# A change to a kernel

A Trainium2 kernel in raw Bass. Each change is traced through the code before it is run; then its result is given, and at the end why.

## The inputs

From the reference program:

~~~python
kernel_name = 'mk_gnn_resnorm_d1_gnn_r8_0dd9b1'
_drawn_inputs = setup_inputs
def setup_inputs(seed: int=0):
    np.random.seed(seed)
    _w = jnp.asarray
    def _rec_inputs():
        import jax
        import jax.numpy as jnp
        _gk = jax.random.key(seed)
        x = -0.000202 + 1 * jax.random.normal(jax.random.fold_in(_gk, 1), (12500, 128), jnp.float32)
        _s = jax.random.randint(jax.random.fold_in(_gk, 2), (100000,), 0, 12500, jnp.int32)
        _d = jax.random.randint(jax.random.fold_in(_gk, 3), (100000,), 0, 12500, jnp.int32)
        _loop = jnp.arange(12500, dtype=jnp.int32)
        src = jnp.concatenate([_s, _d, _loop])
        dst = jnp.concatenate([_d, _s, _loop])
        _o = jnp.argsort(dst, stable=True)
        src = src[_o]
        dst = dst[_o]
        edge_attr_128 = -5.16925e-05 + 1.00005 * jax.random.normal(jax.random.fold_in(_gk, 11), (212500, 128), jnp.float32)
        return (x, src, dst, edge_attr_128)
    x, src, dst, edge_attr_128 = _rec_inputs()
    def _L0_gnn_setup():
        import jax, jax.numpy as jnp
        import numpy as np
        N, E, D = (6250, 100000, 128)
        LN_EPS = 1e-05
        key = jax.random.key(seed)
        ks = jax.random.split(key, 8)
        x = jax.random.normal(ks[0], (N, D), dtype=jnp.float32)
        edge_index = jax.random.randint(ks[1], (2, E), 0, N, dtype=jnp.int64)
        edge_attr = jax.random.normal(ks[2], (E, D), dtype=jnp.float32)
        s_msg = 1.0 / np.sqrt(2 * D)
        s_upd = 1.0 / np.sqrt(2 * D)
        W_msg = jax.random.uniform(ks[3], (2 * D, D), jnp.float32, -s_msg, s_msg)
        b_msg = jax.random.uniform(ks[4], (D,), jnp.float32, -s_msg, s_msg)
        W_upd = jax.random.uniform(ks[5], (2 * D, D), jnp.float32, -s_upd, s_upd)
        b_upd = jax.random.uniform(ks[6], (D,), jnp.float32, -s_upd, s_upd)
        gamma = jnp.ones((D,), jnp.float32)
        beta = jnp.zeros((D,), jnp.float32)
        return {'x': x, 'edge_index': edge_index, 'edge_attr': edge_attr, 'W_msg': W_msg, 'b_msg': b_msg, 'W_upd': W_upd, 'b_upd': b_upd, 'gamma': gamma, 'beta': beta}
    _L0_gnn_all = _L0_gnn_setup()
    _L0_gnn_in = {k: v for k, v in _L0_gnn_all.items() if k in ('W_msg', 'b_msg', 'W_upd', 'b_upd', 'gamma', 'beta')}
    del _L0_gnn_all
    return {'x': x, 'src': src, 'dst': dst, 'edge_attr_128': edge_attr_128, 'L0_gnn_W_msg': _L0_gnn_in['W_msg'], 'L0_gnn_b_msg': _L0_gnn_in['b_msg'], 'L0_gnn_W_upd': _L0_gnn_in['W_upd'], 'L0_gnn_b_upd': _L0_gnn_in['b_upd'], 'L0_gnn_gamma': _L0_gnn_in['gamma'], 'L0_gnn_beta': _L0_gnn_in['beta']}
def setup_inputs(seed=0):
    import zlib
    import numpy as np
    out = dict(_drawn_inputs(seed))
    spreads = {'L0_gnn_gamma': (1.0, 0.2), 'L0_gnn_beta': (0.0, 0.1)}
    factors = {'L0_gnn_b_msg': 6.934}
    for name, (base, spread) in spreads.items():
        noise = np.random.default_rng([zlib.crc32(name.encode()), seed]).standard_normal(out[name].shape)
        drawn = base * np.exp(spread * noise) if base else spread * noise
        out[name] = jnp.asarray(drawn.astype(out[name].dtype))
    for name, factor in factors.items():
        out[name] = (out[name] * factor).astype(out[name].dtype)
    return out
~~~

## The kernel

This version passes the check below. Parts that the changes do not touch are left out, as marked.

~~~python
from contextlib import ExitStack
import concourse.bass as bass
from concourse import mybir
P = 128
TILES = 16
GROUP = 4
GROUPS = TILES // GROUP
BLOCK = TILES * P
RING = 2 * GROUPS
# ... lines 10 to 15 stand in the diff
F32 = mybir.dt.float32
I32 = mybir.dt.int32
U32 = mybir.dt.uint32
BF16 = mybir.dt.bfloat16
AX = mybir.AxisListType
def sizes(n_nodes, n_edges):
    blocks = -(-n_edges // (2 * BLOCK)) * 2
    node_tile = min(P, n_nodes // blocks)
    tiles = -(-n_nodes // node_tile)
    per_pass = WIDE * YRING
    columns = -(-(n_nodes + P) // per_pass) * per_pass
    window = -(-(3 * GROUP * P * n_nodes) // (2 * n_edges) // 16) * 16
    return blocks, node_tile, tiles, columns, max(16, min(window, P))
def graph_layer(nc, xT, x_rows, edgesT, src_tiles, dst_tiles, dst_rows, w_msg, b_msg, w_upd, b_upd, gamma, beta,
# ... lines 30 to 36 stand in the diff
    y_dram = nc.dram_tensor("y_rows", [COLS, F], F32).ap()
    spans_dram = nc.dram_tensor("spans_of_blocks", [NB, 2 * GROUPS], I32).ap()
    with ExitStack() as ctx:
        def sb(name, shape, dt=F32):
            return ctx.enter_context(nc.sbuf_tensor(name, shape, dt))
        def sem(name):
            return ctx.enter_context(nc.semaphore(name))
        acc = sb("acc", [P, 2, COLS])
        edge_buf = sb("edge_buf", [P, 2, BLOCK])
        rows = sb("rows", [P, RING, GROUP * F])
        msg = sb("msg", [P, GROUPS, GROUP * F])
        onehot = sb("onehot", [P, GROUPS, GROUP, WINDOW])
        src_idx = sb("src_idx", [P, NB + 2, TILES], I32)
        gather_idx = sb("gather_idx", [P, 2, TILES], I32)
        dst_idx = sb("dst_idx", [P, NB, TILES], I32)
        dst_rel = sb("dst_rel", [P, NB, GROUPS, GROUP])
        spans = sb("spans", [P, NB, 2 * GROUPS], I32)
        iota_i = sb("iota_i", [P, WIDE], I32)
        iota_f = sb("iota_f", [P, WIDE])
        wm = sb("wm", [P, 2, F])
        wu = sb("wu", [P, 2, F])
        bias_msg = sb("bias_msg", [P, F])
        bias_upd = sb("bias_upd", [P, F])
        gamma_b = sb("gamma_b", [P, F])
        beta_b = sb("beta_b", [P, F])
        ones = sb("ones", [P, P], BF16)
        least = sb("least", [P, GROUPS])
        most = sb("most", [P, GROUPS])
        done_nodes = sb("done_nodes", [P, 1], I32)
        done_f = sb("done_f", [P, 1])
        late = sb("late", [P, GROUPS])
        wide = sb("wide", [P, GROUPS])
# ... lines 69 to 96 stand in the diff
        spans_in = sem("spans_in")
        xt_in = [sem(f"xt_in{k}") for k in range(YRING)]
        y_stored = [sem(f"y_stored{k}") for k in range(YRING)]
        y_product = sem("y_product")
# ... lines 101 to 107 stand in the diff
        z_ready = sem("z_ready")
        onehot_ready = sem("onehot_ready")
        added = [sem(f"added{k}") for k in range(RING)]
        relu_done = sem("relu_done")
# ... lines 112 to 118 stand in the diff
        sqrt_done = sem("sqrt_done")
        out_stored = [sem(f"out_stored{k}") for k in range(2)]
        g_start = sem("g_start")
        g_edges_in = sem("g_edges_in")
        g_idx = sem("g_idx")
        g_gathered = sem("g_gathered")
# ... lines 125 to 129 left out
        g_used = sem("g_used")
        g_stats = [sem(f"g_stats{k}") for k in range(2)]
        g_acc = sem("g_acc")
# ... lines 133 to 198 stand in the diff
                    sp.wait_ge(g_start, 1)
                    sp.wait_ge(g_z, GROUPS * b)
                    sp.dma_start(edge_buf[:, 0, :], edgesT[b, :, :]).then_inc(g_edges_in, 16)
                with sp.Fori(0, NTILES) as t:
                    node_load(sp, t, 0, g_node_in)
                    sp.wait_ge(upd_step, STEPS * (t + UPDATES + 1))
                    node_store(sp, t, 0, g_stored)
                sp.wait_ge(g_stored, 16 * NTILES)
            with sp.Else():
# ... lines 208 to 224 stand in the diff
                    act.wait_ge(added[GROUPS * half + s], i + 1)
# ... lines 226 to 240 stand in the diff
                with act.Fori(0, NB) as b:
                    for s in range(GROUPS):
                        act.wait_ge(g_added, GROUPS * b + s + 1)
                        act.activation(msg[:, s, :], msg[:, s, :], ACT.Relu).then_inc(g_relu, 1)
                with act.Fori(0, NTILES) as t:
                    square_root(t + UPDATES, 0)
                    square_root(t + UPDATES, 1)
            with act.Else():
                act.nop()
        @block.gpsimd
        def _(pool):
            pool.iota(iota_i[:, :], [[1, WIDE]], base=0, channel_multiplier=0).then_inc(const_made, 1)
# ... lines 253 to 284 stand in the diff
                with pool.Fori(1, NB + 1) as n:
                    pool.wait_ge(y_stored[0], 16 * (YGROUPS // YRING))
# ... lines 287 to 293 stand in the diff
        def _(pe):
            pe.wait_ge(consts_in, 32)
            with pe.Fori(0, YGROUPS // YRING) as i:
                for k in range(YRING):
                    g = YRING * i + k
                    pe.wait_ge(xt_in[k], 16 * (i + 1))
                    pe.wait_ge(y_ready, YRING * i)
                    for j in range(GROUP):
# ... lines 302 to 315 stand in the diff
                    pe.matmul(bank_sum, msg[:, s, j * F:(j + 1) * F], hot[:, j, :],
                              start=(first and j == 0), stop=(final and j == GROUP - 1), skip_group_check=True)
                for j in range(GROUP):
                    last = pe.matmul(bank_count, ones[:, :], hot[:, j, :].bitcast(BF16)[:, 1::2],
                                     start=(first and j == 0), stop=(final and j == GROUP - 1), skip_group_check=True)
                return last
            def sum_group(group, s, peeled):
                bank = s % 2
                pe.wait_ge(relu_done, group + 1)
                pe.wait_ge(onehot_ready, group + 1)
                if not (peeled and group < 2):
# ... lines 327 to 337 stand in the diff
                    group = GROUPS * b + s
                    if s == 0:
# ... lines 340 to 358 stand in the diff
                    pe.wait_ge(g_edges_in, 16 * (b + 1))
                    for s in range(GROUPS):
                        pe.wait_ge(g_added, GROUPS * b)
                        edge_products(s, edge_buf[:, 0, :]).then_inc(g_z, 1)
                    with pe.Fori(0, NWIDE) as w:
                        pe.wait_ge(g_relu, GROUPS * (b + 1))
                        pe.wait_ge(g_acc, b * NWIDE + w)
                        for s in range(GROUPS):
                            pe.wait_ge(g_onehot, (b * NWIDE + w) * GROUPS + s + 1)
# ... lines 368 to 374 stand in the diff
        def _(dve):
            step = [0]
            def prepared(ins):
# ... lines 378 to 386 stand in the diff
                    dve.wait_ge(y_stored[k], 16 * i)
# ... lines 388 to 422 stand in the diff
                    dve.wait_ge(sums_ready, GROUPS * (b - 1) + s + 1)
                dve.tensor_tensor(onehot[:, s, :, :],
                                  iota_f[:, 0:WINDOW].unsqueeze(1).to_broadcast([P, GROUP, WINDOW]),
                                  dst_rel[:, b, s, :].unsqueeze(2).to_broadcast([P, GROUP, WINDOW]),
# ... lines 427 to 491 stand in the diff
                    make_onehot(i, half, s, peeled)
                    if s == 1 and not peeled:
                        dve.wait_ge(acc_done, GROUPS * b)
# ... lines 495 to 507 stand in the diff
                dve.tensor_copy(gather_idx[:, half, :], src_idx[:, b + 2, :]).then_inc(idx_ready[half], 1)
            run_block(0, 0, True)
            run_block(0, 1, True)
            with dve.Fori(1, NB // 2) as i:
                run_block(i, 0, False)
# ... lines 513 to 528 stand in the diff
                    dve.tensor_copy(gather_idx[:, 0, :], src_idx[:, b, :]).then_inc(g_idx, 1)
                    for s in range(GROUPS):
                        dve.wait_ge(g_z, GROUPS * b + s + 1)
                        dve.wait_ge(g_gathered, 16 * TILES * (b + 1))
                        dve.wait_ge(g_used, NWIDE * GROUPS * b)
                        dve.tensor_tensor(msg[:, s, :], zp[:, s, :], rows[:, s, :], ALU.add).then_inc(g_added, 1)
                    dve.tensor_copy(wide_dst[:, :], dst_idx[:, b, :]).then_inc(g_dst, 1)
                    with dve.Fori(0, NWIDE) as w:
                        dve.wait_ge(g_dst, b * (NWIDE + 1) + w + 1)
                        for s in range(GROUPS):
                            dve.wait_ge(g_used, (b * NWIDE + w) * GROUPS + s)
                            dve.tensor_tensor(wide_onehot,
                                              iota_f[:, :].unsqueeze(1).to_broadcast([P, GROUP, WIDE]),
                                              wide_dst[:, GROUP * s:GROUP * (s + 1)].unsqueeze(2)
                                              .to_broadcast([P, GROUP, WIDE]), ALU.is_equal).then_inc(g_onehot, 1)
                        dve.wait_ge(g_onehot, (b * NWIDE + w) * GROUPS + GROUPS)
                        dve.tensor_scalar(wide_dst[:, :], wide_dst[:, :], float(WIDE), None, ALU.subtract)\
                            .then_inc(g_dst, 1)
                        dve.wait_ge(g_used, (b * NWIDE + w) * GROUPS + GROUPS)
                        dve.wait_ge(g_acc, b * NWIDE + w)
                        dve.tensor_tensor(acc[:, :, bass.ds(w * WIDE, WIDE)], acc[:, :, bass.ds(w * WIDE, WIDE)],
                                          sums[:, :, :], ALU.add).then_inc(g_acc, 1)
# ... lines 551 to 560 stand in the diff
                dve.nop()
def kernel(x, src, dst, edge_attr_128, L0_gnn_W_msg, L0_gnn_b_msg, L0_gnn_W_upd, L0_gnn_b_upd, L0_gnn_gamma,
# ... lines 563 to 566 left out
    x, src, dst, edges = (np.asarray(a) for a in (x, src, dst, edge_attr_128))
    n, f = x.shape
    e = src.shape[0]
    NB, NT, NTILES, COLS, _ = sizes(n, e)
    xT = np.zeros((f, COLS), x.dtype)
    xT[:, :n] = x.T
    x_rows = np.zeros((NTILES * NT, f), x.dtype)
    x_rows[:n] = x
    edges_p = np.zeros((NB * BLOCK, f), edges.dtype)
    edges_p[:e] = edges
    src_p = np.zeros(((NB + 2) * BLOCK,), src.dtype)
    src_p[:e] = src
    dst_p = np.full((NB * BLOCK,), n, dst.dtype)
    dst_p[:e] = dst
    arrays = {
        "xT": xT,
        "x_rows": x_rows,
        "edgesT": np.ascontiguousarray(edges_p.reshape(NB, BLOCK, f).transpose(0, 2, 1)),
        "src_tiles": np.ascontiguousarray(src_p.reshape(NB + 2, TILES, P).transpose(2, 0, 1)),
        "dst_tiles": np.ascontiguousarray(dst_p.reshape(NB, TILES, P).transpose(2, 0, 1)),
        "dst_rows": dst_p.reshape(NB, BLOCK),
        "w_msg": np.asarray(L0_gnn_W_msg),
        "b_msg": np.asarray(L0_gnn_b_msg),
        "w_upd": np.asarray(L0_gnn_W_upd),
        "b_upd": np.asarray(L0_gnn_b_upd),
        "gamma": np.asarray(L0_gnn_gamma),
        "beta": np.asarray(L0_gnn_beta),
    }
    nc = bacc.Bacc("TRN2", target_bir_lowering=False, num_devices=1)
    args = [nc.dram_tensor(name, a.shape, mybir.dt.from_np(a.dtype), kind="ExternalInput").ap()
            for name, a in arrays.items()]
    out = nc.dram_tensor("out", (NTILES * NT, f), mybir.dt.float32, kind="ExternalOutput").ap()
# ... lines 599 to 601 left out
~~~

## The check

Each version is built for the chip and then run in the instruction-level simulator with its race detector on. The run must end, and the outputs must be finite and agree with the reference within bounds. A version can fail by a data race, a semaphore race, a deadlock, NaN or inf, wrong values, a read of memory that it has not written, or a refusal by the build. The simulator fills memory that was never written with NaN and refuses most reads of bytes that still belong to an earlier tile. The race detector takes semaphore waits and drains, with what follows from them, as order. Queue order serves between TensorE's matmuls and transposes, except in the row-tile case below; on another engine it does not order a compute instruction's write after an earlier compute instruction's read, whatever the distance. It also counts as data races, when nothing orders them, two engines on one PSUM bank and 32-partition quadrant, reads included; two matmuls from different row tiles of one tiling mode into one bank and quadrant; and two Pool instructions in which different Q7 cores both read or both write the same 16 partitions, the cores being counted from each operand's start partition. A wait on an engine's compute instruction covers its earlier compute instructions. Most reads of SBUF or PSUM bytes last written under another tensor's name are refused, padding included.

## Change 1, to the kernel above

~~~diff
--- before.py
+++ after.py
@@ -10,6 +10,7 @@
 LAG = 2
 WIDE = 512
 YRING = 5
+EARLY = RING
 EPS = 1e-5
 ALU = mybir.AluOpType
 ACT = mybir.ActivationFunctionType
@@ -30,7 +31,8 @@
                 out, n_nodes, n_edges):
     NB, NT, NTILES, COLS, WINDOW = sizes(n_nodes, n_edges)
     F = w_msg.shape[1]
-    assert F == P and NTILES > NB - LAG
+    REST = NTILES - (NB - LAG)
+    assert F == P and 0 < REST and REST * F <= 512 and COLS > 2 * YRING * WIDE
     NS = NB * GROUPS
     NWIDE = COLS // WIDE
     YGROUPS = COLS // WIDE
@@ -69,28 +71,38 @@
         found = sb("found", [P, 2 * GROUPS], I32)
         violation = sb("violation", [1, 1], I32)
         xT_buf = sb("xT_buf", [P, 2, NT])
-        x_buf = sb("x_buf", [P, 2, F])
+        x_buf = sb("x_buf", [P, 2, 1, F])
         meanT = sb("meanT", [P, NT])
         inv = sb("inv", [P, NT])
-        hid = sb("hid", [P, F])
-        xbeta = sb("xbeta", [P, F])
-        stats = sb("stats", [P, 2, 6])
-        moments = sb("moments", [P, 2, 2])
-        stdev = sb("stdev", [P, 2])
-        rstd = sb("rstd", [P, 2])
+        hid = sb("hid", [P, 1, F])
+        xbeta = sb("xbeta", [P, 1, F])
+        out_buf = sb("out_buf", [P, 2, 1, F])
+        stats = sb("stats", [P, 2, REST, 6])
+        moments = sb("moments", [P, 2, REST, 2])
+        stdev = sb("stdev", [P, 2, REST])
+        rstd = sb("rstd", [P, 2, REST])
         eps = sb("eps", [P, 1])
-        out_buf = sb("out_buf", [P, 2, F])
+        zeros = sb("zeros", [P, 1])
+        ident = sb("ident", [P, P])
         wide_dst = sb("wide_dst", [P, TILES])
-        xT_in = edge_buf[:, :, :].rearrange("p a b -> p (a b)")[:, 0:YRING * WIDE].rearrange("p (k n) -> p k n", k=YRING)
-        y_out = rows[:, 0:YRING, :]
+        dst_row = sb("dst_row", [P, BLOCK], I32)
+        STAGED = YRING * WIDE
+        xT_in = acc[:, 1, COLS - 2 * STAGED:COLS - STAGED].rearrange("p (k n) -> p k n", k=YRING)
+        y_out = acc[:, 1, COLS - STAGED:COLS].rearrange("p (k n) -> p k n", k=YRING)
         dst_f = msg[:, :, :].rearrange("p a b -> p (a b)")[0:NB, 0:BLOCK].rearrange("p (g e) -> p g e", g=GROUPS)
-        dst_row = sb("dst_row", [P, BLOCK], I32)
         wide_onehot = dst_row[:, :].bitcast(F32).rearrange("p (k n) -> p k n", k=GROUP)
+        last = dst_row[:, :].bitcast(F32)
+        RF, RN = REST * F, REST * NT
+        x_last, xbeta_last, hid_last = (last[:, k * RF:(k + 1) * RF].rearrange("p (t f) -> p t f", f=F) for k in range(3))
+        xT_last, inv_last = (last[:, 3 * RF + k * RN:3 * RF + (k + 1) * RN] for k in range(2))
+        ident_i = x_buf[:, 0, 0, :].bitcast(I32)
+        mean_last = iota_i[:, :].bitcast(F32)[:, 0:RN]
         banks = ctx.enter_context(nc.psum_tensor("banks", [P, 8, 512], F32))
         zp = banks[:, 0:4, :]
         sums = banks[:, 4:6, :]
         hp = banks[:, 6:8, :]
         consts_in = sem("consts_in")
+        first_in = sem("first_in")
         idx_in = sem("idx_in")
         dstrow_in = sem("dstrow_in")
         spans_out = sem("spans_out")
@@ -101,7 +113,9 @@
         y_ready = sem("y_ready")
         const_made = sem("const_made")
         prep = sem("prep")
-        idx_first = sem("idx_first")
+        acc_zeroed = sem("acc_zeroed")
+        turned = sem("turned")
+        turned_back = sem("turned_back")
         idx_ready = [sem(f"idx_ready{k}") for k in range(2)]
         edges_in = [sem(f"edges_in{k}") for k in range(2)]
         gathered = [sem(f"gathered{k}") for k in range(RING)]
@@ -112,7 +126,11 @@
         sums_ready = sem("sums_ready")
         acc_done = sem("acc_done")
         node_in = [sem(f"node_in{k}") for k in range(2)]
+        last_in = sem("last_in")
+        last_stats = [sem(f"last_stats{k}") for k in range(2)]
+        last_stored = sem("last_stored")
         upd_step = sem("upd_step")
+        ident_made = sem("ident_made")
         h_ready = sem("h_ready")
         moments_ready = sem("moments_ready")
         stats_ready = [sem(f"stats_ready{k}") for k in range(4)]
@@ -133,66 +151,64 @@
         g_node_in = sem("g_node_in")
         g_stored = sem("g_stored")
         block = ctx.enter_context(nc.Block())
-        CONSTS = 5
+        CONSTS = 6
         PREP = 13
         STEPS = 11
-        UPDATES = NTILES
+        UPDATES = NB - LAG + 1
         def parity(n):
             return n % 2
         def block_of(i, half):
             return 2 * i + half
         def node_load(sp, t, slot, landed):
             sp.dma_start(xT_buf[:, slot, :], xT[:, bass.ds(t * NT, NT)]).then_inc(landed, 16)
-            sp.dma_start(x_buf[0:NT, slot, :], x_rows[bass.ds(t * NT, NT), :]).then_inc(landed, 16)
+            sp.dma_start(x_buf[0:NT, slot, 0, :], x_rows[bass.ds(t * NT, NT), :]).then_inc(landed, 16)
         def node_store(sp, t, slot, stored):
-            sp.dma_start(out[bass.ds(t * NT, NT), :], out_buf[0:NT, slot, :]).then_inc(stored, 16)
+            sp.dma_start(out[bass.ds(t * NT, NT), :], out_buf[0:NT, slot, 0, :]).then_inc(stored, 16)
         @block.sync
         def _(sp):
-            sp.dma_start(dst_row[0:NB, :], dst_rows).then_inc(dstrow_in, 16)
             sp.dma_start(wm[:, :, :], w_msg.rearrange("(a p) n -> p a n", p=P)).then_inc(consts_in, 16)
-            sp.dma_start(bias_msg[:, :], b_msg.partition_broadcast(P)).then_inc(consts_in, 16)
             for k in range(YRING):
                 sp.dma_start(xT_in[:, k, :], xT[:, k * WIDE:(k + 1) * WIDE]).then_inc(xt_in[k], 16)
-            sp.dma_start(dst_idx[:, :, :], dst_tiles).then_inc(idx_in, 16)
-            sp.dma_start(src_idx[:, :, :], src_tiles).then_inc(idx_in, 16)
+            def store_y(i, k):
+                g = YRING * i + k
+                sp.wait_ge(y_ready, g + 1)
+                sp.dma_start(y_dram[bass.ds(g * WIDE, WIDE), :].rearrange("(j p) f -> p j f", p=P),
+                             y_out[:, k, :].rearrange("p (j f) -> p j f", f=F)).then_inc(y_stored[k], 16)
             with sp.Fori(1, YGROUPS // YRING) as i:
                 for k in range(YRING):
                     sp.wait_ge(y_product, YRING * i + k - YRING + 1)
                     sp.dma_start(xT_in[:, k, :], xT[:, bass.ds((YRING * i + k) * WIDE, WIDE)]).then_inc(xt_in[k], 16)
-            sp.dma_start(wu[:, :, :], w_upd.rearrange("(a p) n -> p a n", p=P)).then_inc(consts_in, 16)
-            sp.dma_start(bias_upd[:, :], b_upd.partition_broadcast(P)).then_inc(consts_in, 16)
-            sp.dma_start(gamma_b[:, :], gamma.partition_broadcast(P)).then_inc(consts_in, 16)
-            sp.dma_start(beta_b[:, :], beta.partition_broadcast(P)).then_inc(consts_in, 16)
-            sp.wait_ge(prep, PREP - 3)
-            sp.dma_start(spans_dram, found[0:NB, :]).then_inc(spans_out, 16)
-            sp.wait_ge(spans_out, 16)
-            sp.dma_start(spans[:, :, :], spans_dram.rearrange("(a b) g -> a (b g)", a=1).to_broadcast([P, NB * 2 * GROUPS])).then_inc(spans_in, 16)
-            sp.wait_ge(y_product, YGROUPS)
+                    store_y(i - 1, k)
+            for half in range(2):
+                sp.dma_start(edge_buf[:, half, :], edgesT[half, :, :]).then_inc(edges_in[half], 16)
+            for k in range(YRING):
+                store_y(YGROUPS // YRING - 1, k)
             def fetch(i, half, least):
                 b = block_of(i, half)
-                if least > 0:
-                    sp.wait_ge(z_ready, GROUPS * (b - 2) + GROUPS)
+                sp.wait_ge(z_ready, GROUPS * (b - 2) + GROUPS)
                 sp.dma_start(edge_buf[:, half, :], edgesT[b, :, :]).then_inc(edges_in[half], 16)
                 if least > 1:
                     sp.wait_ge(upd_step, STEPS * (b - 3))
                     node_store(sp, b - 4, half, out_stored[half])
-                if least > 0:
-                    node_load(sp, b - 2, half, node_in[half])
-            fetch(0, 0, 0)
-            fetch(0, 1, 0)
+                node_load(sp, b - 2, half, node_in[half])
             fetch(1, 0, 1)
             fetch(1, 1, 1)
             with sp.Fori(2, NB // 2) as i:
                 fetch(i, 0, 2)
                 fetch(i, 1, 2)
-            for t in range(NB - LAG, NTILES + LAG):
-                slot = parity(t)
-                sp.wait_ge(upd_step, STEPS * (t - 1))
-                node_store(sp, t - 2, slot, out_stored[slot])
-                if t < NTILES:
-                    node_load(sp, t, slot, node_in[slot])
+            t0 = NB - LAG
+            sp.dma_start(xT_last, xT[:, t0 * NT:NTILES * NT]).then_inc(last_in, 16)
+            sp.dma_start(x_last[0:NT, :, :], x_rows[t0 * NT:NTILES * NT, :].rearrange("(t p) f -> p t f", p=NT))\
+              .then_inc(last_in, 16)
+            for t in (t0 - 2, t0 - 1):
+                sp.wait_ge(upd_step, STEPS * (t + 1))
+                node_store(sp, t, parity(t), out_stored[parity(t)])
+            sp.wait_ge(upd_step, STEPS * UPDATES)
+            sp.dma_start(out[t0 * NT:NTILES * NT, :].rearrange("(t p) f -> p t f", p=NT), hid_last[0:NT, :, :])\
+              .then_inc(last_stored, 16)
             for slot in range(2):
-                sp.wait_ge(out_stored[slot], 16 * ((NTILES - slot + 1) // 2))
+                sp.wait_ge(out_stored[slot], 16 * (t0 // 2))
+            sp.wait_ge(last_stored, 16)
             broken = sp.value_load(violation[0:1, 0:1], min_val=0, max_val=1)
             with sp.If(broken != 0):
                 with sp.Fori(0, NB) as b:
@@ -208,17 +224,36 @@
                 sp.nop()
         @block.scalar
         def _(act):
-            def store_y(i, k):
-                g = YRING * i + k
-                act.wait_ge(y_ready, g + 1)
-                act.dma_start(y_dram[bass.ds(g * WIDE, WIDE), :].rearrange("(j p) f -> p j f", p=P),
-                              y_out[:, k, :].rearrange("p (j f) -> p j f", f=F)).then_inc(y_stored[k], 16)
-            with act.Fori(0, YGROUPS // YRING) as i:
-                for k in range(YRING):
-                    store_y(i, k)
-            def square_root(n, which):
+            act.dma_start(gather_idx[:, :, :], src_tiles[:, 0:2, :]).then_inc(first_in, 16)
+            act.dma_start(dst_row[0:NB, :], dst_rows).then_inc(dstrow_in, 16)
+            act.dma_start(bias_msg[:, :], b_msg.partition_broadcast(P)).then_inc(consts_in, 16)
+            act.dma_start(dst_idx[:, :, :], dst_tiles).then_inc(idx_in, 16)
+            act.dma_start(src_idx[:, :, :], src_tiles).then_inc(idx_in, 16)
+            act.dma_start(wu[:, :, :], w_upd.rearrange("(a p) n -> p a n", p=P)).then_inc(consts_in, 16)
+            act.dma_start(bias_upd[:, :], b_upd.partition_broadcast(P)).then_inc(consts_in, 16)
+            act.dma_start(gamma_b[:, :], gamma.partition_broadcast(P)).then_inc(consts_in, 16)
+            act.dma_start(beta_b[:, :], beta.partition_broadcast(P)).then_inc(consts_in, 16)
+            def zero(columns):
+                act.activation(columns, zeros[:, :].to_broadcast([P, columns.shape[1]]), ACT.Copy).then_inc(acc_zeroed, 1)
+            act.wait_ge(const_made, CONSTS)
+            zero(acc[:, 0, :])
+            act.wait_ge(prep, PREP - 3)
+            act.dma_start(spans_dram, found[0:NB, :]).then_inc(spans_out, 16)
+            act.wait_ge(spans_out, 16)
+            act.dma_start(spans[:, :, :].rearrange("p b g -> p (b g)"),
+                          spans_dram.rearrange("(a b) g -> a (b g)", a=1).to_broadcast([P, NB * 2 * GROUPS]))\
+               .then_inc(spans_in, 16)
+            zero(acc[:, 1, 0:COLS - 2 * STAGED])
+            for group in range(EARLY):
+                act.wait_ge(turned, group + 1)
+                act.activation(rows[:, group, :], banks[:, 6 + group % 2, :], ACT.Copy).then_inc(turned_back, 1)
+            act.wait_ge(y_product, YGROUPS)
+            for k in range(YRING):
+                act.wait_ge(y_stored[k], 16 * (YGROUPS // YRING))
+            zero(acc[:, 1, COLS - 2 * STAGED:COLS])
+            def square_root(n, which, tiles=1):
                 act.wait_ge(moments_ready, 2 * n + which + 1)
-                act.activation(stdev[0:NT, which:which + 1], moments[0:NT, which, 1:2], ACT.Sqrt, bias=eps[0:NT, :])\
+                act.activation(stdev[0:NT, which, 0:tiles], moments[0:NT, which, 0:tiles, 1], ACT.Sqrt, bias=eps[0:NT, :])\
                    .then_inc(sqrt_done, 1)
             def relu(i, half, peeled):
                 for s in range(GROUPS):
@@ -226,15 +261,13 @@
                     act.activation(msg[:, s, :], msg[:, s, :], ACT.Relu).then_inc(relu_done, 1)
                     if s >= 2 and not peeled:
                         square_root(block_of(i, half) - LAG, s - 2)
-            act.wait_ge(const_made, CONSTS)
             relu(0, 0, True)
             relu(0, 1, True)
             with act.Fori(1, NB // 2) as i:
                 relu(i, 0, False)
                 relu(i, 1, False)
-            for t in range(NB - LAG, NTILES):
-                square_root(t, 0)
-                square_root(t, 1)
+            square_root(UPDATES - 1, 0, REST)
+            square_root(UPDATES - 1, 1, REST)
             act.wait_ge(prep, PREP)
             broken = act.value_load(violation[0:1, 0:1], min_val=0, max_val=1)
             with act.If(broken != 0):
@@ -253,32 +286,31 @@
             pool.iota(done_nodes[:, :], [[0, 1]], base=NT * (1 - LAG), channel_multiplier=NT).then_inc(const_made, 1)
             pool.memset(ones[:, :], 1.0).then_inc(const_made, 1)
             pool.memset(eps[:, :], EPS).then_inc(const_made, 1)
-            pool.memset(acc[:, :, :], 0.0).then_inc(const_made, 1)
-            def gather(slot, half, tile, done):
+            pool.memset(zeros[:, :], 0.0).then_inc(const_made, 1)
+            pool.iota(ident_i, [[1, P]], base=0, channel_multiplier=-1).then_inc(const_made, 1)
+            def gather(table, slot, half, tile, done):
                 pool.indirect_dma_start(
-                    rows[:, slot, tile % GROUP * F:(tile % GROUP + 1) * F], None, y_dram,
+                    rows[:, slot, tile % GROUP * F:(tile % GROUP + 1) * F], None, table,
                     bass.IndirectOffsetOnAxis(ap=gather_idx[:, half, tile:tile + 1].bitcast(U32), axis=0),
                 ).then_inc(done, 16)
-            def gather_block(i, half, peeled):
+            def gather_block(i, half):
                 pool.wait_ge(y_stored[0], 16 * (YGROUPS // YRING))
-                if peeled:
-                    pool.wait_ge(idx_first, half + 1)
-                else:
-                    pool.wait_ge(idx_ready[half], i)
+                pool.wait_ge(idx_ready[half], i)
                 for s in range(GROUPS):
                     slot = GROUPS * half + s
-                    if not peeled:
-                        pool.wait_ge(y_stored[0], 16 * (YGROUPS // YRING))
-                        pool.wait_ge(added[slot], i)
+                    pool.wait_ge(y_stored[0], 16 * (YGROUPS // YRING))
+                    pool.wait_ge(added[slot], i)
                     for j in range(GROUP):
-                        gather(slot, half, GROUP * s + j, gathered[slot])
+                        gather(y_dram, slot, half, GROUP * s + j, gathered[slot])
+            pool.wait_ge(first_in, 16)
+            for slot in range(EARLY):
+                for j in range(GROUP):
+                    gather(x_rows, slot, slot // GROUPS, GROUP * (slot % GROUPS) + j, gathered[slot])
             for k in range(YRING):
                 pool.wait_ge(y_stored[k], 16 * (YGROUPS // YRING))
-            gather_block(0, 0, True)
-            gather_block(0, 1, True)
             with pool.Fori(1, NB // 2) as i:
-                gather_block(i, 0, False)
-                gather_block(i, 1, False)
+                gather_block(i, 0)
+                gather_block(i, 1)
             pool.wait_ge(prep, PREP)
             broken = pool.value_load(violation[0:1, 0:1], min_val=0, max_val=1)
             with pool.If(broken != 0):
@@ -287,7 +319,7 @@
                     pool.wait_ge(g_idx, n)
                     for s in range(GROUPS):
                         for j in range(GROUP):
-                            gather(s, 0, GROUP * s + j, g_gathered)
+                            gather(y_dram, s, 0, GROUP * s + j, g_gathered)
             with pool.Else():
                 pool.nop()
         @block.tensor
@@ -302,14 +334,25 @@
                         last = pe.matmul(banks[:, k, j * F:(j + 1) * F], xT_in[:, k, j * P:(j + 1) * P], wm[:, 0, :],
                                          start=True, stop=True)
                     last.then_inc(y_product, 1)
+            pe.wait_ge(const_made, CONSTS)
+            pe.wait_ge(ident_made, 1)
+            for group in range(EARLY):
+                pe.wait_ge(gathered[group], 16 * GROUP)
+                if group >= 2:
+                    pe.wait_ge(turned_back, group - 1)
+                for j in range(GROUP):
+                    last = pe.transpose(banks[:, 6 + group % 2, j * P:(j + 1) * P], rows[:, group, j * F:(j + 1) * F],
+                                        ident[:, :])
+                last.then_inc(turned, 1)
             pe.wait_ge(y_ready, YGROUPS)
-            pe.wait_ge(const_made, CONSTS)
             pe.wait_ge(consts_in, 16 * 6)
-            def edge_products(s, edges):
+            def edge_products(s, edges, early=None):
                 for j in range(GROUP):
                     tile = GROUP * s + j
-                    last = pe.matmul(zp[:, s, j * F:(j + 1) * F], edges[:, tile * P:(tile + 1) * P], wm[:, 1, :],
-                                     start=True, stop=True)
+                    z = zp[:, s, j * F:(j + 1) * F]
+                    last = pe.matmul(z, edges[:, tile * P:(tile + 1) * P], wm[:, 1, :], start=True, stop=early is None)
+                    if early is not None:
+                        last = pe.matmul(z, rows[:, early, j * P:(j + 1) * P], wm[:, 0, :], start=False, stop=True)
                 return last
             def window_sums(bank_sum, bank_count, s, hot, first=True, final=True):
                 for j in range(GROUP):
@@ -327,11 +370,16 @@
                     pe.wait_ge(acc_done, group - 1)
                 window_sums(sums[:, bank, 0:WINDOW], sums[:, bank, WINDOW:2 * WINDOW], s, onehot[:, s, :, :])\
                     .then_inc(sums_ready, 1)
-            def update(n, t_slot, h_slot, landed, landed_at):
+            def update(n, h_bank, x_t, mean_t, tiles, landed, landed_at):
                 pe.wait_ge(landed, landed_at)
-                pe.matmul(hp[0:NT, h_slot, 0:F], xT_buf[:, t_slot, :], wu[:, 0, :], start=True, stop=False)
-                pe.wait_ge(upd_step, STEPS * n + 3)
-                pe.matmul(hp[0:NT, h_slot, 0:F], meanT[:, :], wu[:, 1, :], start=False, stop=True).then_inc(h_ready, 1)
+                for t in range(tiles):
+                    nodes = slice(t * NT, (t + 1) * NT)
+                    h = hp[0:NT, h_bank, t * F:(t + 1) * F]
+                    pe.matmul(h, x_t[:, nodes], wu[:, 0, :], start=True, stop=False, skip_group_check=True)
+                    if t == 0:
+                        pe.wait_ge(upd_step, STEPS * n + 3)
+                    last = pe.matmul(h, mean_t[:, nodes], wu[:, 1, :], start=False, stop=True, skip_group_check=True)
+                last.then_inc(h_ready, 1)
             def run_block(i, half, peeled):
                 b = block_of(i, half)
                 for s in range(GROUPS):
@@ -340,19 +388,20 @@
                         pe.wait_ge(edges_in[half], 16 * (i + 1))
                     if not (peeled and group < 4):
                         pe.wait_ge(added[GROUPS * (1 - half) + s], i + half)
-                    edge_products(s, edge_buf[:, half, :]).then_inc(z_ready, 1)
+                    if peeled:
+                        pe.wait_ge(turned_back, group + 1)
+                    edge_products(s, edge_buf[:, half, :], early=group if peeled else None).then_inc(z_ready, 1)
                     if not (peeled and group < 1):
                         sum_group(group - 1, (s - 1) % GROUPS, peeled)
                     if s == 2 and not peeled:
-                        update(b - LAG, half, half, node_in[half], 32 * i)
+                        update(b - LAG, half, xT_buf[:, half, :], meanT, 1, node_in[half], 32 * i)
             run_block(0, 0, True)
             run_block(0, 1, True)
             with pe.Fori(1, NB // 2) as i:
                 run_block(i, 0, False)
                 run_block(i, 1, False)
             sum_group(NS - 1, GROUPS - 1, False)
-            for t in range(NB - LAG, NTILES):
-                update(t, parity(t), parity(t), node_in[parity(t)], 32 * (t // 2 + 1))
+            update(UPDATES - 1, 0, xT_last, mean_last, REST, last_in, 32)
             broken = pe.value_load(violation[0:1, 0:1], min_val=0, max_val=1)
             with pe.If(broken != 0):
                 with pe.Fori(0, NB) as b:
@@ -368,7 +417,7 @@
                             window_sums(sums[:, 0, :], sums[:, 1, :], s, wide_onehot, first=(s == 0),
                                         final=(s == GROUPS - 1)).then_inc(g_used, 1)
                 with pe.Fori(0, NTILES) as t:
-                    update(t + UPDATES, 0, 0, g_node_in, 32 * (t + 1))
+                    update(t + UPDATES, 0, xT_buf[:, 0, :], meanT, 1, g_node_in, 32 * (t + 1))
             with pe.Else():
                 pe.nop()
         @block.vector
@@ -378,9 +427,6 @@
                 step[0] += 1
                 ins.then_inc(prep, 1)
                 dve.wait_ge(prep, step[0])
-            dve.wait_ge(const_made, 3)
-            prepared(dve.tensor_copy(iota_f[:, :], iota_i[:, :]))
-            prepared(dve.tensor_copy(done_f[:, :], done_nodes[:, :]))
             def bias_y(i, k, peeled):
                 dve.wait_ge(y_product, YRING * i + k + 1)
                 if not peeled:
@@ -388,35 +434,39 @@
                 dve.tensor_tensor(y_out[:, k, :].rearrange("p (j f) -> p j f", f=F),
                                   banks[:, k, :].rearrange("p (j f) -> p j f", f=F),
                                   bias_msg[:, :].unsqueeze(1).to_broadcast([P, GROUP, F]), ALU.add).then_inc(y_ready, 1)
-            for k in range(YRING):
-                if k == 0:
-                    dve.wait_ge(consts_in, 32)
-                bias_y(0, k, True)
+            dve.wait_ge(const_made, CONSTS)
+            prepared(dve.tensor_copy(iota_f[:, :], iota_i[:, :]))
+            prepared(dve.tensor_copy(done_f[:, :], done_nodes[:, :]))
+            dve.tensor_scalar(ident[:, :], ident_i, 0.0, None, ALU.is_equal).then_inc(ident_made, 1)
+            dve.wait_ge(consts_in, 16 * 6)
+            bias_y(0, 0, True)
+            dve.wait_ge(dstrow_in, 16)
+            prepared(dve.tensor_copy(dst_f, dst_row[0:NB, :].rearrange("p (g e) -> p g e", g=GROUPS)))
+            bias_y(0, 1, True)
+            prepared(dve.tensor_reduce(least[0:NB, :], dst_f, AX.X, ALU.min))
+            bias_y(0, 2, True)
+            prepared(dve.tensor_reduce(most[0:NB, :], dst_f, AX.X, ALU.max))
+            bias_y(0, 3, True)
+            prepared(dve.tensor_scalar(late[0:NB, :], least[0:NB, :], -1.0, done_f[0:NB, 0:1], ALU.mult, ALU.add))
+            prepared(dve.tensor_tensor(wide[0:NB, :], most[0:NB, :], least[0:NB, :], ALU.subtract))
+            prepared(dve.scalar_tensor_tensor(wide[0:NB, :], wide[0:NB, :], float(1 - WINDOW), late[0:NB, :],
+                                              ALU.add, ALU.max))
+            prepared(dve.tensor_copy(found[0:NB, 0:GROUPS], least[0:NB, :]))
+            prepared(dve.tensor_scalar(found[0:NB, GROUPS:2 * GROUPS], wide[0:NB, :], 0.0, None, ALU.is_gt))
+            assert step[0] == PREP - 3
+            bias_y(0, 4, True)
             with dve.Fori(1, YGROUPS // YRING) as i:
                 for k in range(YRING):
                     bias_y(i, k, False)
             dve.wait_ge(idx_in, 32)
-            for half in range(2):
-                dve.tensor_copy(gather_idx[:, half, :], src_idx[:, half, :]).then_inc(idx_first, 1)
-            dve.wait_ge(dstrow_in, 16)
-            prepared(dve.tensor_copy(dst_f, dst_row[0:NB, :].rearrange("p (g e) -> p g e", g=GROUPS)))
-            prepared(dve.tensor_reduce(least[0:NB, :], dst_f, AX.X, ALU.min))
-            prepared(dve.tensor_reduce(most[0:NB, :], dst_f, AX.X, ALU.max))
-            prepared(dve.tensor_scalar(late[0:NB, :], least[0:NB, :], -1.0, done_f[0:NB, 0:1], ALU.mult, ALU.add))
-            prepared(dve.tensor_tensor(wide[0:NB, :], most[0:NB, :], least[0:NB, :], ALU.subtract))
-            prepared(dve.scalar_tensor_tensor(wide[0:NB, :], wide[0:NB, :], float(1 - WINDOW), late[0:NB, :], ALU.add, ALU.max))
-            prepared(dve.tensor_copy(found[0:NB, 0:GROUPS], least[0:NB, :]))
-            prepared(dve.tensor_scalar(found[0:NB, GROUPS:2 * GROUPS], wide[0:NB, :], 0.0, None, ALU.is_gt))
-            assert step[0] == PREP - 3
             dve.wait_ge(spans_in, 16)
             prepared(dve.tensor_tensor(dst_rel[:, :, :, :],
                                        dst_idx[:, :, :].rearrange("p b (g j) -> p b g j", g=GROUPS),
                                        spans[:, :, 0:GROUPS].unsqueeze(3).to_broadcast([P, NB, GROUPS, GROUP]),
                                        ALU.subtract))
             prepared(dve.tensor_reduce(violation[0:1, 0:1], spans[0:1, :, GROUPS:2 * GROUPS], AX.XY, ALU.max))
-            prepared(dve.memset(stats[:, :, :], 0.0))
+            prepared(dve.memset(stats[:, :, :, :], 0.0))
             assert step[0] == PREP
-            dve.wait_ge(const_made, CONSTS)
             def make_onehot(i, half, s, peeled):
                 b = block_of(i, half)
                 if not (peeled and half == 0):
@@ -427,65 +477,85 @@
                                   ALU.is_equal).then_inc(onehot_ready, 1)
             def accumulate(group, s, base, peeled):
                 dve.wait_ge(sums_ready, group + 1)
-                if not (peeled and group == 0):
+                if peeled and group == 0:
+                    dve.wait_ge(acc_zeroed, 3)
+                else:
                     dve.wait_ge(acc_done, group)
                 dve.tensor_tensor(acc[:, :, bass.ds(base, WINDOW)], acc[:, :, bass.ds(base, WINDOW)],
                                   sums[:, s % 2, 0:2 * WINDOW].rearrange("p (a w) -> p a w", a=2),
                                   ALU.add).then_inc(acc_done, 1)
             def base_of(b, s):
                 return dve.value_load(spans[0:1, b, s:s + 1], min_val=0, max_val=n_nodes)
-            def update_steps(n, t, slot, h_slot, stats_sems, stats_at):
+            def update_steps(n, t0, tiles, h_bank, x_t, xb, r, done, mean, inverse, stats_sems, stats_at):
                 at = [0]
                 def wait():
                     dve.wait_ge(upd_step, STEPS * n + at[0])
                 def did(ins):
                     ins.then_inc(upd_step, 1)
                     at[0] += 1
-                h = hp[0:NT, h_slot, 0:F]
-                x_t = x_buf[0:NT, slot, :]
-                r = hid[0:NT, :]
-                count = acc[:, 1, bass.ds(t * NT, NT)]
-                total = acc[:, 0, bass.ds(t * NT, NT)]
-                def moments_of(which, source):
+                def each_row(row):
+                    return row[0:NT, :].unsqueeze(1).to_broadcast([NT, tiles, F])
+                h = hp[0:NT, h_bank, 0:tiles * F].rearrange("p (t f) -> p t f", f=F)
+                x_t, xb, r, done = (v[0:NT, :, :] for v in (x_t, xb, r, done))
+                total, count = (acc[:, k, bass.ds(t0 * NT, tiles * NT)] for k in range(2))
+                def moments_of(which):
                     wait()
-                    dve.bn_stats(stats[0:NT, which, :], source).then_inc(stats_sems[which], 1)
+                    for t in range(tiles):
+                        ins = dve.bn_stats(stats[0:NT, which, t, :], r[:, t, :])
+                    ins.then_inc(stats_sems[which], 1)
                     dve.wait_ge(const_made, CONSTS)
                     dve.wait_ge(stats_sems[which], stats_at)
-                    dve.bn_aggr(moments[0:NT, which, :], stats[0:NT, which, :]).then_inc(moments_ready, 1)
+                    for t in range(tiles):
+                        ins = dve.bn_aggr(moments[0:NT, which, t, :], stats[0:NT, which, t, :])
+                    ins.then_inc(moments_ready, 1)
                 def invert(which):
                     dve.wait_ge(sqrt_done, 2 * n + which + 1)
-                    did(dve.reciprocal(rstd[0:NT, which:which + 1], stdev[0:NT, which:which + 1]))
+                    did(dve.reciprocal(rstd[0:NT, which, 0:tiles], stdev[0:NT, which, 0:tiles]))
                 def first():
-                    did(dve.tensor_scalar(inv[:, :], count, 1.0, None, ALU.max))
+                    did(dve.tensor_scalar(inverse, count, 1.0, None, ALU.max))
                     wait()
-                    did(dve.reciprocal(inv[:, :], inv[:, :]))
+                    did(dve.reciprocal(inverse, inverse))
                     wait()
-                    did(dve.tensor_tensor(meanT[:, :], total, inv[:, :], ALU.mult))
-                def second():
+                    did(dve.tensor_tensor(mean, total, inverse, ALU.mult))
+                def second(landed, landed_at):
+                    dve.wait_ge(landed, landed_at)
+                    did(dve.tensor_tensor(xb, x_t, each_row(beta_b), ALU.add))
                     dve.wait_ge(h_ready, n + 1)
-                    did(dve.tensor_tensor(r, h, bias_upd[0:NT, :], ALU.add))
-                    did(dve.tensor_tensor(xbeta[0:NT, :], x_t, beta_b[0:NT, :], ALU.add))
-                    moments_of(0, r)
+                    did(dve.tensor_tensor(r, h, each_row(bias_upd), ALU.add))
+                    moments_of(0)
                 def third():
                     invert(0)
-                    did(dve.scalar_tensor_tensor(r, r, moments[0:NT, 0, 0:1], gamma_b[0:NT, :], ALU.subtract, ALU.mult))
+                    for t in range(tiles):
+                        ins = dve.scalar_tensor_tensor(r[:, t, :], r[:, t, :], moments[0:NT, 0, t, 0:1], gamma_b[0:NT, :],
+                                                       ALU.subtract, ALU.mult)
+                    did(ins)
                     wait()
-                    did(dve.scalar_tensor_tensor(r, r, rstd[0:NT, 0:1], xbeta[0:NT, :], ALU.mult, ALU.add))
+                    for t in range(tiles):
+                        ins = dve.scalar_tensor_tensor(r[:, t, :], r[:, t, :], rstd[0:NT, 0, t:t + 1], xb[:, t, :],
+                                                       ALU.mult, ALU.add)
+                    did(ins)
                     wait()
                     did(dve.scalar_tensor_tensor(r, r, 0.0, x_t, ALU.max, ALU.add))
-                    moments_of(1, r)
-                def fourth(stored, stored_at):
+                    moments_of(1)
+                def fourth(stored=None, stored_at=0):
                     invert(1)
                     wait()
-                    dve.wait_ge(stored, stored_at)
-                    did(dve.tensor_scalar(out_buf[0:NT, slot, :], r, moments[0:NT, 1, 0:1], rstd[0:NT, 1:2],
-                                          ALU.subtract, ALU.mult))
+                    if stored is not None:
+                        dve.wait_ge(stored, stored_at)
+                    for t in range(tiles):
+                        ins = dve.tensor_scalar(done[:, t, :], r[:, t, :], moments[0:NT, 1, t, 0:1],
+                                                rstd[0:NT, 1, t:t + 1], ALU.subtract, ALU.mult)
+                    did(ins)
                     assert at[0] == STEPS, at[0]
                 return first, second, third, fourth
+            def update_tile(n, t, slot, stats_sems, stats_at):
+                return update_steps(n, t, 1, slot, x_buf[:, slot, :, :], xbeta, hid, out_buf[:, slot, :, :],
+                                    meanT[:, :], inv[:, :], stats_sems, stats_at)
             def run_block(i, half, peeled):
                 b = block_of(i, half)
                 if not peeled:
-                    first, second, third, fourth = update_steps(b - LAG, b - LAG, half, half, stats_ready[2 * half:2 * half + 2], i)
+                    first, second, third, fourth = update_tile(b - LAG, b - LAG, half,
+                                                               stats_ready[2 * half:2 * half + 2], i)
                 for s in range(GROUPS):
                     group = GROUPS * b + s
                     slot = GROUPS * half + s
@@ -495,13 +565,19 @@
                         first()
                     dve.wait_ge(z_ready, group + 1)
                     dve.wait_ge(gathered[slot], 16 * GROUP * (i + 1))
-                    dve.tensor_tensor(msg[:, s, :], zp[:, s, :], rows[:, slot, :], ALU.add).then_inc(added[slot], 1)
+                    if peeled:
+                        ins = dve.tensor_tensor(msg[:, s, :].rearrange("p (j f) -> p j f", f=F),
+                                                zp[:, s, :].rearrange("p (j f) -> p j f", f=F),
+                                                bias_msg[:, :].unsqueeze(1).to_broadcast([P, GROUP, F]), ALU.add)
+                    else:
+                        ins = dve.tensor_tensor(msg[:, s, :], zp[:, s, :], rows[:, slot, :], ALU.add)
+                    ins.then_inc(added[slot], 1)
                     if s == 1 and not peeled:
                         dve.wait_ge(upd_step, STEPS * (b - LAG) + 3)
                     if not (peeled and group == 0):
                         accumulate(group - 1, (s - 1) % GROUPS, base_of(b, s - 1) if s else base_of(b - 1, GROUPS - 1), peeled)
                     if s == 2 and not peeled:
-                        second()
+                        second(node_in[half], 32 * i)
                     if s == 3 and not peeled:
                         third()
                         fourth(out_stored[half], 16 * (i - 1))
@@ -513,16 +589,17 @@
                 run_block(i, 1, False)
             accumulate(NS - 1, (NS - 1) % GROUPS, base_of(NB - 1, GROUPS - 1), False)
             dve.wait_ge(acc_done, NS)
-            for t in range(NB - LAG, NTILES):
-                first, second, third, fourth = update_steps(t, t, parity(t), parity(t),
-                                                            stats_ready[2 * parity(t):2 * parity(t) + 2], t // 2 + 1)
-                first()
-                second()
-                third()
-                fourth(out_stored[parity(t)], 16 * (t // 2))
+            first, second, third, fourth = update_steps(
+                UPDATES - 1, NB - LAG, REST, 0, x_last, xbeta_last, hid_last, hid_last, mean_last, inv_last,
+                last_stats, 1)
+            first()
+            second(last_in, 32)
+            third()
+            fourth()
             broken = dve.value_load(violation[0:1, 0:1], min_val=0, max_val=1)
             with dve.If(broken != 0):
                 dve.wait_ge(upd_step, STEPS * UPDATES)
+                dve.wait_ge(last_stored, 16)
                 dve.memset(acc[:, :, :], 0.0).then_inc(g_start, 1)
                 dve.wait_ge(g_start, 1)
                 with dve.Fori(0, NB) as b:
@@ -551,10 +628,9 @@
                 dve.wait_ge(g_acc, NB * NWIDE)
                 with dve.Fori(1, NTILES + 1) as m:
                     t = m - 1
-                    dve.wait_ge(g_node_in, 32 * m)
-                    first, second, third, fourth = update_steps(t + UPDATES, t, 0, 0, g_stats, m)
+                    first, second, third, fourth = update_tile(t + UPDATES, t, 0, g_stats, m)
                     first()
-                    second()
+                    second(g_node_in, 32 * m)
                     third()
                     fourth(g_stored, 16 * t)
             with dve.Else():
~~~

### Trace

1. The diff, hunk by hunk.
- `EARLY = RING` is 8. `REST` and a longer assert are added.
- Buffers: node buffers gain a tile dimension. `zeros` and `ident` are new. `xT_in` and `y_out` move into `acc[:, 1, ...]`. The last three node tiles live in `dst_row` and `iota_i`, and `ident_i` in `x_buf`.
- Semaphores: `first_in`, `acc_zeroed`, `turned`, `turned_back`, `last_in`, `last_stats`, `last_stored` and `ident_made` come in; `idx_first` goes.
- Counts: `CONSTS` becomes 6 and `UPDATES` becomes `NB - LAG + 1`.
- SP keeps `wm`, the xT loads and the edges, takes over the y stores, and loses the other constants, the index loads and the spans exchange.
- ACT issues those DMAs, zeros `acc`, and copies transposes from banks 6 and 7 into `rows`.
- Pool gathers `x_rows` for blocks 0 and 1.
- PE transposes those rows and adds their product into `zp`. `update` takes several tiles.
- DVE interleaves preparation with `bias_y`, adds `bias_msg` in peeled blocks, and does one batched final update.

2. Sizes. `NB` = 2*ceil(212500/4096) = 104; `NT` = min(128, 120) = 120; `NTILES` = 105; `COLS` = 12800; `WINDOW` = 48; `YGROUPS` = 25, five passes. `REST` = 105 - 102 = 3 and 3*128 = 384 <= 512; 12800 > 5120. The assert holds. The views of `dst_row` need 3*384 + 2*360 = 1872 of 2048 floats, and `mean_last` 360 of 512. SBUF growth is small, so no sum is due.

3. Pool constants. Increments come from `iota_i`, `done_nodes`, `ones`, `eps`, `zeros` and `ident_i`: six, equal to `CONSTS`. All start at partition 0, so the cores keep their partitions. `ident_i` holds j - p, and `is_equal` 0.0 makes the identity. The first `node_load` into `x_buf` slot 0 waits `z_ready` >= 4, which PE raises only after `ident_made`. This alias closes there.

4. Constants. Who meets which wait on `consts_in`? Increments of 16 now come from `wm` on SP, and from `bias_msg`, `wu`, `bias_upd`, `gamma_b` and `beta_b` on ACT. None of the five on ACT has a wait in front of it: the first ACT wait, `act.wait_ge(const_made, CONSTS)`, follows them all. The total is 96.

DVE was altered to `dve.wait_ge(consts_in, 16 * 6)`, which demands all six. PE opens with `pe.wait_ge(consts_in, 32)`. That line lies between the hunk of lines 287 to 293 and the hunk starting at 302, so it is unchanged.

5. Before the change, what made 32 exact? SP issued `wm` and `bias_msg`, then the loop with `sp.wait_ge(y_product, ...)`, and only then `wu` and the rest. `y_product` is raised by PE after its wait for 32, so only two DMAs could supply the 32. The diff removes that order.

Now `bias_msg` and `wu` can give 32 while `wm` has not landed, or partial increments of six DMAs can add up to 32. The Trainium skill's DMA page states that completion is not FIFO per issuing engine, and that a count shared by DMAs in flight can pass before a given one has landed. Issuing `wm` first on SP therefore does not make this wait for 32 exact.

The next PE work is `pe.matmul(banks[:, k, ...], xT_in[:, k, ...], wm[:, 0, :], ...)`. Its other waits are `xt_in[k]` and `y_ready` >= 0 on the first trip. The later `pe.wait_ge(consts_in, 16 * 6)` comes after all y products and the transposes. DVE's wait for 96 orders only trips from i = 1, through `y_ready` >= 5. The suspicion is confirmed: a wait for 32 that different increments can meet.

6. The y pass. Load i into slot k waits `y_product` >= 5(i-1)+k+1, so its previous reader is done. `bias_y` waits `y_stored[k]` >= 16*i before rewriting. The last SP stores, passes 4 for k = 0 to 4, bring each `y_stored[k]` to 80. ACT zeros the staging columns only after `y_product` >= 25 and all `y_stored` >= 80. DVE waits `acc_zeroed` >= 3 before its first accumulation. Closed.

7. Could the start-up deadlock? ACT waits `prep` >= 10; DVE reaches it after `bias_y(0, 3, True)`, which needs only PE's first four products. DVE's remaining biases need PE products and SP stores, neither of which needs ACT after its opening DMAs. `spans_in` then follows ACT's wait on `spans_out`. No cycle.

8. Early rows. Pool waits `first_in` >= 16, then gathers groups 0 to 7 from `x_rows`. PE waits `gathered[group]` >= 64, transposes into bank 6 + group % 2, and for group 2 waits `turned_back` >= 1, so group 0 has left bank 6. For group 7 it waits for 6. ACT waits `turned` >= group + 1 before reading PSUM and overwriting `rows`. PE waits `turned_back` >= group + 1 before the product.

Each j starts with its edge matmul and finishes with the row matmul before the next `start=True` clears the bank's bits, so sums stay whole. `gather_block` waits `added[slot]` >= 1 before reuse. DVE adds `bias_msg`, which raw x lacks and y holds.

9. Indices. DVE overwrites `gather_idx` only after its waits on the half's `gathered` semaphores, and reads `src_idx` after `idx_in` >= 32. That semaphore has exactly two DMAs, so 32 is exact there, unlike on `consts_in`.

10. The tail. Steps are 3 + 2 + 4 + 2 = 11 = `STEPS`. The batched update writes three 128-column outputs in bank 6, each finished before the next starts. `second(last_in, 32)` covers both loads. Tiles 0 to 101 give 51 stores per slot, matching `16 * (t0 // 2)`. The fallback waits `last_stored` before `dst_row` is reused. Closed.

11. Weighing. Only steps 4 and 5 leave a fault. The ambiguous wait is present on every schedule, since six increments stand unordered against a threshold of two, and it comes at PE's first instruction. The forecast is a semaphore race on `consts_in`.

Verdict before the run: it fails with a semaphore race (chance of passing: 6 in 100).

### Result

The version failed with a semaphore race.

~~~text
SemaphoreRace: PE (I-811) waits for semaphore $100 consts_in >= 32, which can be met by SP (I-52) (incremented it to 16), Activation (I-335) (incremented it to 32) and also by Activation (I-340) (incremented it to 80), Activation (I-341) (incremented it to 96): on hardware the wait may pass after either.
~~~

## Trying a fix

Steps 4 and 5 found this. PE's I-811 is its opening wait for 32 on `consts_in`; SP's I-52 (16) fits `wm`, and Activation's I-335 (32), I-340 (80) and I-341 (96) are from ACT's five loads. On `consts_in`, only all six, 96, prove `wm` landed.

~~~diff
--- before.py
+++ after.py
@@ -325,5 +325,5 @@
         @block.tensor
         def _(pe):
-            pe.wait_ge(consts_in, 32)
+            pe.wait_ge(consts_in, 16 * 6)
             with pe.Fori(0, YGROUPS // YRING) as i:
                 for k in range(YRING):
~~~

The threshold now equals the total of the six constant loads, so no other increment can meet it and `wm` is complete before the first product. All six are issued without a wait on PE or DVE, so no deadlock arises. The other waits on `consts_in` already ask for 96, and `idx_in` and `last_in` each count exactly their two loads. The main risk is a second fault hidden in the reworked start-up or tail. Chance of passing: 88 in 100.

The patched version passed the check.

The pass confirms that a threshold of 96 removes the semaphore race, and no second fault shows on the path that ran; the patched version was not run on a chip. It is a cure with more order than needed: the y products read only `wm` of the six, but PE's opening wait now covers `bias_msg`, as it did before the change, and also `wu`, `bias_upd`, `gamma_b` and `beta_b`. The extra order falls on the first trip, five groups of products, since later trips already stand behind DVE's wait for 96 through `y_ready`. A semaphore for `wm` alone would avoid it.

## Why change 1 failed

The deciding rule is the checker's, shown in its message: a wait must not be one that different, unordered increments can meet. The Trainium skill's DMA page adds that a count shared by DMAs in flight can pass before one of them has landed. Before the change, SP's loop of `y_product` waits held back `wu` and the rest until PE had passed its own wait.

The trace in hindsight. The forecast before the change was right, and steps 4 and 5 decided it. In the patched version PE's wait for 96 counts the full increments of all six loads, `wm` among them.

The pass also supports, for the checker, the closings of steps 6 to 10 on the path it ran, whose lines the patch leaves as they are. Step 7 still holds with the higher threshold, since ACT's opening loads wait for nothing. Nothing printed shows that the fallback of step 10 ran, so its clause rests on the code alone.

To carry over. When loads that share one semaphore are reordered or move to another queue, recount every partial-threshold wait on it: the threshold is sound only if each increment it does not count is ordered after the wait, or after the increments that it counts. Otherwise restore such an order, let the wait ask for the full total, or give the early load its own semaphore.
